# Reordering of the hand-over from stage one to the FFN: first two output tiles on the tensor engine, the matching split order on the scalar and vector engines, and one residual correction moved to GpSimd

A Trainium2 kernel in raw Bass, reviewed for correctness before it was run.

## The reference

~~~python
import numpy as np
import jax
import jax.numpy as jnp
def _softmax(x, axis=-1):
    return jax.nn.softmax(x, axis=axis)
def _gelu(x):
    return jax.nn.gelu(x, approximate=True)
def _silu(x):
    return jax.nn.silu(x)
def _sigmoid(x):
    return jax.nn.sigmoid(x)
def _layernorm(x, axis=-1, eps=1e-05):
    m = jnp.mean(x, axis=axis, keepdims=True)
    v = jnp.var(x, axis=axis, keepdims=True)
    return (x - m) / jnp.sqrt(v + eps)
def _scatter_add(tgt, idx, src, axis=0):
    return tgt.at[idx].add(src)
def _segment_sum(src, seg, n):
    return jax.ops.segment_sum(src, seg, n)
kernel_name = 'mk_xattn_ffn_d1_seqx_r4_3669d0'
def setup_inputs(seed: int=0):
    np.random.seed(seed)
    _w = jnp.asarray
    def _rec_inputs():
        import jax
        import jax.numpy as jnp
        _rk = jax.random.key(seed)
        x = -0.000125 + 0.9999 * jax.random.normal(jax.random.fold_in(_rk, 1), (2, 512, 1024), jnp.float32)
        _lenS = 512 - jax.random.randint(jax.random.fold_in(_rk, 7), (2,), 0, max(1, 512 // 4) + 1, jnp.int32)
        _lenS2 = 1024 - jax.random.randint(jax.random.fold_in(_rk, 8), (2,), 0, max(1, 1024 // 4) + 1, jnp.int32)
        _ctx_4096P = jax.random.normal(jax.random.fold_in(_rk, 11), (2, 16, 1024), jnp.float32)
        _ctx_4096c = jax.random.dirichlet(jax.random.fold_in(_rk, 511), 0.3 * jnp.ones((16,), jnp.float32), (2, 1024))
        _ctx_4096t = jnp.einsum('bsk,bkd->bsd', _ctx_4096c, _ctx_4096P)
        _ctx_4096t = _ctx_4096t * jax.lax.rsqrt(jnp.mean(jnp.square(_ctx_4096t)) + 1e-12) * 0.953939
        ctx_4096 = -5.72187e-05 + 0.999849 * (_ctx_4096t + 0.3 * jax.random.normal(jax.random.fold_in(_rk, 611), (2, 1024, 1024), jnp.float32))
        return (x, ctx_4096)
    x, ctx_4096 = _rec_inputs()
    def _L0_xattn_setup():
        import jax, jax.numpy as jnp
        import numpy as np
        QMIN = 0.0
        QMAX = 255.0
        def fake_quant(x, scale, zp):
            s = scale.reshape(())
            z = zp.reshape(())
            q = jnp.clip(jnp.round(x / s + z), QMIN, QMAX)
            return (q - z) * s
        key = jax.random.key(seed)
        k1, k2 = jax.random.split(key)
        B, M, K, N = (4, 512, 1024, 1024)
        x1 = jax.random.normal(k1, (B, M, K), dtype=jnp.float32)
        x2 = jax.random.normal(k2, (B, K, N), dtype=jnp.float32)
        x1_scale = jnp.full((1,), 8.0 / 255.0, dtype=jnp.float32)
        x1_zp = jnp.full((1,), 128.0, dtype=jnp.float32)
        x2_scale = jnp.full((1,), 8.0 / 255.0, dtype=jnp.float32)
        x2_zp = jnp.full((1,), 128.0, dtype=jnp.float32)
        return {'x1': x1, 'x2': x2, 'x1_scale': x1_scale, 'x1_zp': x1_zp, 'x2_scale': x2_scale, 'x2_zp': x2_zp}
    _L0_xattn_all = _L0_xattn_setup()
    _L0_xattn_in = {k: v for k, v in _L0_xattn_all.items() if k in ('x1_scale', 'x1_zp', 'x2_scale', 'x2_zp')}
    del _L0_xattn_all
    def _L0_ffn_setup():
        import jax, jax.numpy as jnp
        import numpy as np
        D_IN = 1024
        D_OUT = 1024
        RANK = 16
        NUM_EXPERTS = 8
        TOP_K = 2
        SCALING = 32.0 / RANK
        key = jax.random.key(seed)
        ks = jax.random.split(key, 6)
        x = jax.random.normal(ks[0], (4, 512, D_IN), dtype=jnp.float32)
        W_base = jax.random.normal(ks[1], (D_OUT, D_IN), dtype=jnp.float32) * (1.0 / np.sqrt(D_IN))
        b_base = jax.random.normal(ks[2], (D_OUT,), dtype=jnp.float32) * 0.01
        W_router = jax.random.normal(ks[3], (NUM_EXPERTS, D_IN), dtype=jnp.float32) * 0.01
        A_stack = jax.random.uniform(ks[4], (NUM_EXPERTS, RANK, D_IN), dtype=jnp.float32, minval=-1.0, maxval=1.0) * (1.0 / np.sqrt(D_IN))
        B_stack = jax.random.normal(ks[5], (NUM_EXPERTS, D_OUT, RANK), dtype=jnp.float32) * 0.02
        return {'x': x, 'W_base': W_base, 'b_base': b_base, 'W_router': W_router, 'A_stack': A_stack, 'B_stack': B_stack}
    _L0_ffn_all = _L0_ffn_setup()
    _L0_ffn_in = {k: v for k, v in _L0_ffn_all.items() if k in ('W_base', 'b_base', 'W_router', 'A_stack', 'B_stack')}
    del _L0_ffn_all
    return {'x': x, 'ctx_4096': ctx_4096, 'L0_xattn_x1_scale': _L0_xattn_in['x1_scale'], 'L0_xattn_x1_zp': _L0_xattn_in['x1_zp'], 'L0_xattn_x2_scale': _L0_xattn_in['x2_scale'], 'L0_xattn_x2_zp': _L0_xattn_in['x2_zp'], 'L0_ffn_W_base': _L0_ffn_in['W_base'], 'L0_ffn_b_base': _L0_ffn_in['b_base'], 'L0_ffn_W_router': _L0_ffn_in['W_router'], 'L0_ffn_A_stack': _L0_ffn_in['A_stack'], 'L0_ffn_B_stack': _L0_ffn_in['B_stack']}
def reference(x, ctx_4096, L0_xattn_x1_scale, L0_xattn_x1_zp, L0_xattn_x2_scale, L0_xattn_x2_zp, L0_ffn_W_base, L0_ffn_b_base, L0_ffn_W_router, L0_ffn_A_stack, L0_ffn_B_stack):
    import jax
    import jax.numpy as jnp
    def _L0_xattn_ref(x1, x2, x1_scale, x1_zp, x2_scale, x2_zp):
        import jax, jax.numpy as jnp
        import numpy as np
        QMIN = 0.0
        QMAX = 255.0
        def fake_quant(x, scale, zp):
            s = scale.reshape(())
            z = zp.reshape(())
            q = jnp.clip(jnp.round(x / s + z), QMIN, QMAX)
            return (q - z) * s
        q1 = fake_quant(x1, x1_scale, x1_zp)
        q2 = fake_quant(x2, x2_scale, x2_zp)
        return jnp.matmul(q1, q2)
    def _L0_ffn_ref(x, W_base, b_base, W_router, A_stack, B_stack):
        import jax, jax.numpy as jnp
        import numpy as np
        D_IN = 1024
        D_OUT = 1024
        RANK = 16
        NUM_EXPERTS = 8
        TOP_K = 2
        SCALING = 32.0 / RANK
        orig_shape = x.shape
        xf = x.reshape(-1, D_IN)
        logits = xf @ W_router.T
        probs = jax.nn.softmax(logits, axis=-1)
        topk_p, topk_i = jax.lax.top_k(probs, TOP_K)
        topk_p = topk_p / jnp.sum(topk_p, axis=-1, keepdims=True)
        combine = jnp.sum(jax.nn.one_hot(topk_i, NUM_EXPERTS, dtype=xf.dtype) * topk_p[..., None], axis=1)
        h = jnp.einsum('nd,erd->ner', xf, A_stack)
        h = h * combine[..., None]
        lora_out = jnp.einsum('ner,eor->no', h, B_stack) * SCALING
        base_out = xf @ W_base.T + b_base
        out = base_out + lora_out
        return out.reshape(orig_shape[:-1] + (D_OUT,))
    x = x + _L0_xattn_ref(_layernorm(x, axis=-1), ctx_4096, L0_xattn_x1_scale, L0_xattn_x1_zp, L0_xattn_x2_scale, L0_xattn_x2_zp)
    x = x + _L0_ffn_ref(_layernorm(x, axis=-1), L0_ffn_W_base, L0_ffn_b_base, L0_ffn_W_router, L0_ffn_A_stack, L0_ffn_B_stack)
    return x
_drawn_inputs = setup_inputs
def setup_inputs(seed=0):
    import zlib
    import numpy as np
    out = dict(_drawn_inputs(seed))
    spreads = {}
    factors = {'L0_ffn_b_base': 64.0,
     'L0_ffn_W_router': 8.0,
     'L0_ffn_A_stack': 8.0,
     'L0_ffn_B_stack': 8.0}
    for name, (base, spread) in spreads.items():
        noise = np.random.default_rng([zlib.crc32(name.encode()), seed]).standard_normal(out[name].shape)
        drawn = base * np.exp(spread * noise) if base else spread * noise
        out[name] = jnp.asarray(drawn.astype(out[name].dtype))
    for name, factor in factors.items():
        out[name] = (out[name] * factor).astype(out[name].dtype)
    return out
~~~

## The kernel before

This version passed the check below.

Parts that the change does not touch are left out, as marked.

~~~python
from contextlib import ExitStack
import concourse.bass as bass
from concourse import mybir
P = 128
ALU = mybir.AluOpType
ACT = mybir.ActivationFunctionType
AX = mybir.AxisListType
F32 = mybir.dt.float32
F32R = mybir.dt.float32r
F16 = mybir.dt.float16
BF16 = mybir.dt.bfloat16
U8 = mybir.dt.uint8
I32 = mybir.dt.int32
U32 = mybir.dt.uint32
OFFSET = 1024.0
OFFSET_PAIR = 0x64006400
MIDDLE = 128.0
EPS = 1e-5
Y_SCALE = 1024.0
W_TOP = 16384.0
FLOOR = 1e-30
EXPONENT = 0x7F800000
RSQRT_SEED = float(0x5F3759DF)
SCALING = 2.0
def xattn_ffn(nc, x, ctx_kv, quant, w_t, bias, ar_t, b_t, out):
    B, S, D = x.shape
    T = B * S // P
    K = D // P
    ER = b_t.shape[0]
    EX = 8
    RANK = ER // EX
    AR = ar_t.shape[1] // K
    H = 512
    NH = D // H
    N = B * K
    WARM_UP = 32
    RING = 8
    TB = T // B
# ... lines 39 to 43 left out
    with ExitStack() as stack:
        def sb(name, shape, dt):
            return stack.enter_context(nc.sbuf_tensor(name, shape, dt))
        def sem(name):
            return stack.enter_context(nc.semaphore(name))
# ... lines 49 to 95 left out
        q_scale = sb("q_scale", [P, T], F32)
        q_bias = sb("q_bias", [P, T], F32)
        rowsum = sb("rowsum", [P, T], F32)
        row_term = sb("row_term", [P, T], F32)
        y_scale = sb("y_scale", [P, T], F32)
        y_bias = sb("y_bias", [P, T], F32)
        top = sb("top", [P, 8], F32)
        top_i = sb("top_i", [P, 8], U32)
        top_f = sb("top_f", [P, 8], F32)
        gate = sb("gate", [P, 8], F32)
        c1 = sb("c1", [P, EX], F32)
        c2 = sb("c2", [P, EX], F32)
        cw = sb("cw", [P, EX], F32)
        ps = stack.enter_context(nc.psum_tensor("ps", [P, 8, H], F32))
        (s12, d1, z2c, col_scale, col_bias, row_scale, row_shift, centre_1, minus_centre, den_scale,
         w_undo, ratio) = (con[:, i:i + 1] for i in range(12))
        def s1_bank(t):
            return 2 * (t % 2)
        def a1_bank(t):
            return 4 + t % 2
        def low_bytes(tile):
            return tile.bitcast(U8)[:, 0:2 * D:2]
        COLSUM_BANK = 6
        PEAK_BANK = 6
        PEAK_W_BANK = 4
        YT_BANKS = slice(6, 8)
        OUT_BANK = [0, 4]
        AR_BANK = 2
        HCT = slice(256, 256 + P)
        LAST_PIECES = ((0, H), (H, H + H // 2), (H + H // 2, D))
        PEAKS = 2 + K
        FIRST = 2
        FIRST_ADDS = 3
        quant_in = sem("quant_in")
        x0_half = sem("x0_half")
        x_in = [sem(f"x_in{t}") for t in range(T)]
        stage_in = [sem(f"stage_in{r}") for r in range(RING)]
        ar_in, b_in, bias_in = sem("ar_in"), sem("b_in"), sem("bias_in")
        stored = sem("stored")
        ident_ready, iota_ready, ident16_ready, ones_ready = (sem(n) for n in ("ident_ready", "iota_ready",
                                                                              "ident16_ready", "ones_ready"))
        a1_filled, a1_rest_filled, a2_filled = sem("a1_filled"), sem("a1_rest_filled"), sem("a2_filled")
        a2_middle_filled, expert_ready = sem("a2_middle_filled"), sem("expert_ready")
        consts_ready = sem("consts_ready")
        vec_step = sem("vec_step")
        x_scaled, x_measured, x_quantised = (sem(n) for n in ("x_scaled", "x_measured", "x_quantised"))
        x_quantised_pool, x1_ready_first = sem("x_quantised_pool"), sem("x1_ready_first")
        a1_transposed, a1t_ready = sem("a1_transposed"), sem("a1t_ready")
        ctx_ready = sem("ctx_ready")
        stage1_done, x1_summed = sem("stage1_done"), sem("x1_summed")
        colsum_done, corr_ready, x1_ready = sem("colsum_done"), sem("corr_ready"), sem("x1_ready")
        rows_summed = sem("rows_summed")
        ar_diag_ready, ar_peaks_done = sem("ar_diag_ready"), sem("ar_peaks_done")
        ar_scale_ready, ar_hi_ready, ar_lo_ready = sem("ar_scale_ready"), sem("ar_hi_ready"), sem("ar_lo_ready")
        peaks_act = sem("peaks_act")
        w_diag_ready, w_peaks_done, w_scale_ready = sem("w_diag_ready"), sem("w_peaks_done"), sem("w_scale_ready")
        w_hi_ready, w_lo_ready = sem("w_hi_ready"), sem("w_lo_ready")
        b_hi_ready, b_lo_ready = sem("b_hi_ready"), sem("b_lo_ready")
        y_measured, pool_step = sem("y_measured"), sem("pool_step")
        y_scaled, y_ready, y_transposed = sem("y_scaled"), sem("y_ready"), sem("y_transposed")
        y_hi_ready, y_lo_ready, y_hi_turned, y_lo_turned = (sem(n) for n in ("y_hi_ready", "y_lo_ready",
                                                                             "y_hi_turned", "y_lo_turned"))
        first_half_hi, first_half_lo = sem("first_half_hi"), sem("first_half_lo")
        yt_hi_ready, yt_lo_ready = sem("yt_hi_ready"), sem("yt_lo_ready")
        ar_done = sem("ar_done")
        gate_diff, gate_exp, hc_ready = sem("gate_diff"), sem("gate_exp"), sem("hc_ready")
        hc_transposed, hct_hi_ready, hct_lo_ready = sem("hc_transposed"), sem("hct_hi_ready"), sem("hct_lo_ready")
        out_done, bias_added, out_summed = sem("out_done"), sem("bias_added"), sem("out_summed")
        def quantised(t):
            return (x_quantised, t + 1) if t < FIRST else (x_quantised_pool, t + 1 - FIRST)
        def ready_x1(t):
            return (x1_ready_first, t + 1) if t < FIRST_ADDS else (x1_ready, t + 1 - FIRST_ADDS)
        def staged(n):
            return stage_in[n % RING], 16 * (n // RING + 1)
        block = stack.enter_context(nc.Block())
        @block.sync
        def _(sp):
            def load_x(t):
                sp.dma_start(xs[:, t, :], x_tiles[t]).then_inc(x_in[t], 16)
            def load_staged(n):
                if n >= RING:
                    sp.wait_ge(ctx_ready, n - RING + 1)
                src = ctx_tiles[n] if n < N else w_tiles[n - N]
                sp.dma_start(stage[:, n % RING, :], src).then_inc(stage_in[n % RING], 16)
            def transpose_y(t):
                sp.wait_ge(out_done, t - 1)
                sp.wait_ge(y_hi_ready, t - 1)
                sp.dma_start_transpose(out=yt_hi[:, t % 2, :, :], in_=y_hi).then_inc(y_hi_turned, 16)
                sp.wait_ge(y_lo_ready, t - 1)
                sp.dma_start_transpose(out=yt_lo[:, t % 2, :, :], in_=y_lo).then_inc(y_lo_turned, 16)
            sp.dma_start(xs[:, 0, 0:H], x_tiles[0][:, 0:H]).then_inc(x0_half, 16)
            sp.dma_start(xs[:, 0, H:D], x_tiles[0][:, H:D]).then_inc(x_in[0], 16)
# ... lines 188 to 208 left out
            for t in range(T - 1):
                if t + 2 < T:
                    transpose_y(t + 2)
                sp.wait_ge(out_summed, t + 1)
                sp.dma_start(out_tiles[t], xs[:, t, :]).then_inc(stored, 16)
            for i, (start, end) in enumerate(LAST_PIECES):
                sp.wait_ge(out_summed, T + i)
                sp.dma_start(out_tiles[T - 1][:, start:end], xs[:, T - 1, start:end]).then_inc(stored, 16)
            sp.wait_ge(stored, 16 * (T - 1 + len(LAST_PIECES)))
        @block.gpsimd
        def _(pool):
            def fill(tile):
                return nc.gpsimd.memset(tile.rearrange("p t d -> p (t d)").bitcast(U32), OFFSET_PAIR)
            def add_corr(t):
                pool.wait_ge(x1_summed, t + 1)
                pool.wait_ge(corr_ready, t // TB + 1)
                nc.gpsimd.tensor_tensor(xs[:, t, :], xs[:, t, :], corr[:, t // TB, :], ALU.add).then_inc(x1_ready, 1)
            steps = [0]
            def then(ins):
                steps[0] += 1
                ins.then_inc(pool_step, 1)
                pool.wait_ge(pool_step, steps[0])
            def inverse_roots(mv, w):
                whole, guess, part = root[:, 0, w], root[:, 1, w], root[:, 2, w]
# ... lines 233 to 239 left out
            def scale_x(first, last):
                w = slice(first, last)
                pool.wait_ge(x_measured, last)
                inverse = inverse_roots(mvx, w)
                then(nc.gpsimd.tensor_scalar(q_scale[:, w], inverse, inv_s[:, 0:1], None, ALU.mult))
# ... lines 245 to 247 left out
            def quantise_x(t):
                pool.wait_ge(x_scaled, t + 1)
                nc.gpsimd.tensor_scalar(low_bytes(a1[:, t, :]), xs[:, t, :], q_scale[:, t:t + 1],
                                        q_bias[:, t:t + 1], ALU.mult, ALU.add).then_inc(x_quantised_pool, 1)
            def scale_y(first, last):
                w = slice(first, last)
                pool.wait_ge(y_measured, last)
                inverse = inverse_roots(mvy, w)
                then(nc.gpsimd.tensor_scalar(y_scale[:, w], inverse, Y_SCALE, None, ALU.mult))
                then(nc.gpsimd.tensor_tensor(root[:, 2, w], mvy[:, w, 0], y_scale[:, w], ALU.mult))
                nc.gpsimd.tensor_scalar(y_bias[:, w], root[:, 2, w], -1.0, None,
                                        ALU.mult).then_inc(y_scaled, last - first)
            nc.gpsimd.memset(ident[:, :], 0.0).then_inc(ident_ready, 1)
            pool.wait_ge(ident_ready, 1)
            nc.gpsimd.affine_select(out=ident[:, :], in_=ident[:, :], compare_op=ALU.not_equal, fill=1.0,
                                    base=0, pattern=[[-1, P]], channel_multiplier=1).then_inc(ident_ready, 1)
            then(nc.gpsimd.memset(minus_half[:, :], -0.5))
            for first, last in ((0, 4), (4, 8)):
                fill(a2[:, first:last, :]).then_inc(a2_filled, 1)
            nc.gpsimd.iota(expert_i[:, :], pattern=[[1, EX]], base=0, channel_multiplier=0).then_inc(iota_ready, 1)
            fill(a1[:, 4:8, :]).then_inc(a1_rest_filled, 1)
            fill(a2[:, 12:16, :]).then_inc(a2_filled, 1)
            pool.wait_ge(consts_ready, 1)
            pool.wait_ge(a1_filled, 2)
            pool.wait_ge(a1_rest_filled, 1)
            scale_x(1, 2)
            for t in range(2, 6):
                scale_x(t, t + 1)
                quantise_x(t)
            scale_x(6, 8)
            quantise_x(6)
            quantise_x(7)
            scale_y(0, 2)
            pool.wait_ge(b_lo_ready, 1)
            add_corr(3)
            scale_y(2, 3)
            add_corr(4)
            scale_y(3, 4)
            for t in range(5, T):
                add_corr(t)
                scale_y(t - 1, t)
            scale_y(T - 1, T)
        @block.scalar
        def _(act):
            def quantise_ctx(n):
                if n in (0, 4, 12):
                    act.wait_ge(a2_filled, {0: 1, 4: 2, 12: 3}[n])
                elif n == 8:
                    act.wait_ge(a2_middle_filled, 2)
                act.wait_ge(*staged(n))
                nc.scalar.activation(low_bytes(a2[:, n, :]), stage[:, n % RING, :], ACT.Identity,
                                     bias=prm[:, 3:4], scale=inv_s[:, 2:3]).then_inc(ctx_ready, 1)
            def make_corr(b):
                act.wait_ge(colsum_done, b + 1)
                nc.scalar.activation(corr[:, b, :].rearrange("p (h n) -> p h n", h=NH),
                                     ps[:, COLSUM_BANK:COLSUM_BANK + NH, :], ACT.Identity,
                                     bias=col_bias, scale=col_scale).then_inc(corr_ready, 1)
            def sum_row(t):
                act.wait_ge(*quantised(t))
                act.wait_ge(peaks_act, PEAKS)
                if t >= 2:
                    act.wait_ge(rows_summed, t - 1)
                nc.scalar.activation(junk[:, t % 2, :], a1[:, t, :], ACT.Copy, bias=-OFFSET - MIDDLE,
                                     accum_out=rowsum[:, t:t + 1]).then_inc(rows_summed, 1)
            def peaks_ar():
                act.wait_ge(ar_in, 16)
                nc.scalar.activation(junk[:, 0, :].rearrange("p (k c) -> p k c", k=K), ar_raw[:, :, 0:ER], ACT.Abs,
                                     accum_out=peak[:, 0:1]).then_inc(peaks_act, 1)
                nc.scalar.activation(junk[:, 1, 0:K * EX].rearrange("p (k c) -> p k c", k=K), ar_raw[:, :, ER:AR],
                                     ACT.Abs, accum_out=peak[:, 1:2]).then_inc(peaks_act, 1)
            def peak_w(k):
                act.wait_ge(*staged(N + k))
                act.wait_ge(peaks_act, k + 1)
                nc.scalar.activation(junk[:, k % 2, :], stage[:, k, :], ACT.Abs,
                                     accum_out=peak[:, 2 + k:3 + k]).then_inc(peaks_act, 1)
            def split_ar():
                act.wait_ge(ar_scale_ready, 1)
                for cols, i in ((slice(0, ER), 0), (slice(ER, AR), 1)):
                    nc.scalar.activation(ar_hi[:, :, cols], ar_raw[:, :, cols], ACT.Identity,
                                         scale=scale[:, i:i + 1]).then_inc(ar_hi_ready, 1)
            def split_w(k):
                act.wait_ge(*staged(N + k))
                act.wait_ge(w_scale_ready, 1)
                nc.scalar.activation(w_hi[:, k, :], stage[:, k, :], ACT.Identity,
                                     scale=scale[:, 2:3]).then_inc(w_hi_ready, 1)
            def split_b():
                act.wait_ge(b_in, 16)
                nc.scalar.activation(b_hi[:, :], b_raw[:, :], ACT.Copy).then_inc(b_hi_ready, 1)
# ... lines 336 to 343 left out
            def split_first_yt():
                act.wait_ge(y_transposed, 1)
                for h, ready in ((0, first_half_hi), (1, yt_hi_ready)):
                    nc.scalar.activation(yt_hi[:, 0, h * K // 2:(h + 1) * K // 2, :].rearrange("p k c -> p (k c)"),
                                         ps[:, YT_BANKS.start + h, :], ACT.Copy).then_inc(ready, 1)
            def split_yt(t):
                act.wait_ge(y_transposed, t + 1)
                nc.scalar.activation(yt_hi[:, t % 2, :, :].rearrange("p (h k) c -> p h (k c)", h=2),
                                     ps[:, YT_BANKS, :], ACT.Copy).then_inc(yt_hi_ready, 1)
            def round_y(t):
                if t > 2:
                    act.wait_ge(y_hi_turned, 16 * (t - 2))
                act.wait_ge(stage1_done, T)
                act.wait_ge(y_ready, t + 1)
                nc.scalar.activation(y_hi, y[:, :], ACT.Copy).then_inc(y_hi_ready, 1)
            def gate_weight(t):
                act.wait_ge(gate_diff, t + 1)
                nc.scalar.activation(gate[:, 1:2], gate[:, 0:1], ACT.Exp, scale=ar_undo[:, 0:1]).then_inc(gate_exp, 1)
            def split_hct(t):
                act.wait_ge(hc_transposed, t + 1)
                nc.scalar.activation(hct_hi[:, :], ps[:, AR_BANK, HCT], ACT.Copy).then_inc(hct_hi_ready, 1)
            act.dma_start(prm[:, :], quant.partition_broadcast(P)).then_inc(quant_in, 16)
            act.wait_ge(ones_ready, 1)
            nc.scalar.activation(gate[:, 0:1], ones16[:, 0:1], ACT.Copy)
            act.wait_ge(quant_in, 16)
            act.wait_ge(consts_ready, 1)
            for n in range(8):
                quantise_ctx(n)
            act.wait_ge(consts_ready, 2)
            make_corr(0)
            for n in range(8, N):
                quantise_ctx(n)
            peaks_ar()
            for k in range(4):
                peak_w(k)
            make_corr(1)
            for k in range(4, K):
                peak_w(k)
            split_ar()
            make_y(0)
            split_w(0)
            split_first_yt()
            split_w(1)
            split_w(2)
            make_y(1)
            split_b()
            for k in range(3, K):
                split_w(k)
            gate_weight(0)
            split_yt(1)
            split_hct(0)
            sum_row(0)
            sum_row(1)
            for t in range(1, T):
                gate_weight(t)
                if t + 1 < T:
                    make_y(t + 1)
                    round_y(t + 1)
                split_hct(t)
                if t + 1 < T:
                    sum_row(t + 1)
        @block.vector
        def _(dve):
            steps = [0]
            def then(ins):
                steps[0] += 1
                ins.then_inc(vec_step, 1)
                dve.wait_ge(vec_step, steps[0])
            def statistics_y(t):
                dve.wait_ge(*ready_x1(t))
                nc.vector.bn_stats(bny[:, t, 0, :], xs[:, t, 0:H])
                then(nc.vector.bn_stats(bny[:, t, 1, :], xs[:, t, H:D]))
                nc.vector.bn_aggr(mvy[:, t, :], bny[:, t, :, :].rearrange("p a b -> p (a b)")).then_inc(y_measured, 1)
            def statistics_x(t):
                dve.wait_ge(x0_half if t == 0 else x_in[t], 16)
                nc.vector.bn_stats(bnx[:, t, 0, :], xs[:, t, 0:H])
                dve.wait_ge(x_in[t], 16)
                then(nc.vector.bn_stats(bnx[:, t, 1, :], xs[:, t, H:D]))
                nc.vector.bn_aggr(mvx[:, t, :], bnx[:, t, :, :].rearrange("p a b -> p (a b)")).then_inc(x_measured, 1)
            def scale_first_x():
                w = slice(0, 1)
                half, whole, product = rsx[:, 0, w], rsx[:, 1, w], rsx[:, 4, w]
                odd, even = rsx[:, 3, w], rsx[:, 2, w]
                dve.wait_ge(x_measured, 1)
                mean, var = mvx[:, w, 0], mvx[:, w, 1]
                def newton(old, new, first, second, third):
                    first()
                    then(nc.vector.tensor_tensor(product, half, old, ALU.mult))
                    second()
                    then(nc.vector.tensor_tensor(product, product, old, ALU.mult))
                    third()
# ... lines 435 to 464 left out
            def quantise_x(t):
                dve.wait_ge(x_scaled, t + 1)
                nc.vector.tensor_scalar(low_bytes(a1[:, t, :]), xs[:, t, :], q_scale[:, t:t + 1],
                                        q_bias[:, t:t + 1], ALU.mult, ALU.add).then_inc(x_quantised, 1)
            def take_a1t(t):
                dve.wait_ge(a1_transposed, t + 1)
                if t >= 4:
# ... lines 472 to 475 left out
            def sum_x1(t):
                dve.wait_ge(stage1_done, t + 1)
                dve.wait_ge(*quantised(t))
                nc.vector.scalar_tensor_tensor(
# ... lines 480 to 482 left out
                    op0=ALU.mult, op1=ALU.add).then_inc(x1_summed, 1)
            def add_corr(t):
                dve.wait_ge(x1_summed, t + 1)
                dve.wait_ge(corr_ready, t // TB + 1)
# ... lines 487 to 504 left out
            def scale_ar():
# ... lines 506 to 513 left out
                dve.wait_ge(ar_scale_ready, 1)
            def split_ar():
                dve.wait_ge(ar_hi_ready, 2)
                for cols, i in ((slice(0, ER), 0), (slice(ER, AR), 1)):
# ... lines 518 to 520 left out
            def peaks_w():
                dve.wait_ge(peaks_act, PEAKS)
                then(nc.vector.tensor_reduce(top_w[:, :], peak[:, 2:2 + K], AX.X, ALU.max))
                spread(top_w[:, :], 2).then_inc(w_diag_ready, 1)
            def scale_w():
                dve.wait_ge(w_peaks_done, 1)
# ... lines 527 to 531 left out
                dve.wait_ge(w_scale_ready, 1)
            def split_w(k):
                dve.wait_ge(w_hi_ready, k + 1)
                nc.vector.scalar_tensor_tensor(out=w_lo[:, k, :], in0=stage[:, k, :], scalar=scale[:, 2:3],
                                               in1=w_hi[:, k, :], op0=ALU.mult,
                                               op1=ALU.subtract).then_inc(w_lo_ready, 1)
            def split_b():
                dve.wait_ge(b_hi_ready, 1)
                nc.vector.tensor_tensor(b_lo[:, :], b_raw[:, :], b_hi[:, :].bitcast(F32),
                                        ALU.subtract).then_inc(b_lo_ready, 1)
            def split_first_yt():
                for h, hi_ready, lo_ready in ((0, first_half_hi, first_half_lo), (1, yt_hi_ready, yt_lo_ready)):
                    part = (slice(None), 0, slice(h * K // 2, (h + 1) * K // 2))
                    dve.wait_ge(hi_ready, 1)
                    nc.vector.tensor_tensor(yt_lo[part].rearrange("p k c -> p (k c)"), ps[:, YT_BANKS.start + h, :],
                                            yt_hi[part].rearrange("p k c -> p (k c)"),
                                            ALU.subtract).then_inc(lo_ready, 1)
            def split_yt(t):
                def halves(a):
                    return a.rearrange("p (h k) c -> p h (k c)", h=2)
                dve.wait_ge(yt_hi_ready, t + 1)
                nc.vector.tensor_tensor(halves(yt_lo[:, t % 2, :, :]), ps[:, YT_BANKS, :],
                                        halves(yt_hi[:, t % 2, :, :]), ALU.subtract).then_inc(yt_lo_ready, 1)
            def rest_y(t):
                dve.wait_ge(stage1_done, T)
                dve.wait_ge(y_ready, t + 1)
                dve.wait_ge(y_hi_ready, t - 1)
                if t > 2:
                    dve.wait_ge(y_lo_turned, 16 * (t - 2))
                nc.vector.tensor_tensor(y_lo, y[:, :], y_hi, ALU.subtract).then_inc(y_lo_ready, 1)
            def gate_tile(t):
# ... lines 563 to 577 left out
                nc.vector.tensor_tensor(hc[:, :].rearrange("p (e r) -> p e r", e=EX),
                                        ps[:, AR_BANK, 0:ER].rearrange("p (e r) -> p e r", e=EX),
                                        cw[:, :].unsqueeze(2).to_broadcast([P, EX, RANK]),
                                        ALU.mult).then_inc(hc_ready, 1)
            def split_hct(t):
                dve.wait_ge(hct_hi_ready, t + 1)
                nc.vector.tensor_tensor(hct_lo[:, :], ps[:, AR_BANK, HCT], hct_hi[:, :].bitcast(F32),
                                        ALU.subtract).then_inc(hct_lo_ready, 1)
            def add_bias(t):
# ... lines 587 to 591 left out
                nc.vector.scalar_tensor_tensor(out=xs[:, t, :], in0=xs[:, t, :], scalar=row_term[:, t:t + 1],
                                               in1=bias_sb[:, :], op0=ALU.add, op1=ALU.add).then_inc(bias_added, 1)
            def sum_out(t):
                dve.wait_ge(out_done, t + 1)
                dve.wait_ge(bias_added, t + 1)
                nc.vector.scalar_tensor_tensor(
                    out=xs[:, t, :].rearrange("p (h n) -> p h n", n=H),
                    in0=ps[:, OUT_BANK[t % 2]:OUT_BANK[t % 2] + NH, :], scalar=w_undo,
                    in1=xs[:, t, :].rearrange("p (h n) -> p h n", n=H),
                    op0=ALU.mult, op1=ALU.add).then_inc(out_summed, 1)
            nc.vector.memset(ones16[:, :], 1.0).then_inc(ones_ready, 1)
            nc.vector.memset(ones_b[:, :], 1.0).then_inc(ones_ready, 1)
# ... lines 604 to 613 left out
            nc.vector.reciprocal(inv_s[:, 0:1], prm[:, 0:1])
            nc.vector.reciprocal(inv_s[:, 2:3], prm[:, 2:3]).then_inc(consts_ready, 1)
            statistics_x(0)
            dve.wait_ge(a1_filled, 2)
            scale_first_x()
            quantise_x(0)
            statistics_x(1)
            take_a1t(0)
            quantise_x(1)
            statistics_x(2)
            take_a1t(1)
            statistics_x(3)
            take_a1t(2)
            sum_x1(0)
            sum_x1(1)
            statistics_x(4)
            take_a1t(3)
            statistics_x(5)
            sum_x1(2)
            add_corr(0)
            take_a1t(4)
            statistics_x(6)
            statistics_x(7)
            sum_x1(3)
            add_corr(1)
            statistics_y(0)
            take_a1t(5)
            statistics_y(1)
            peaks_ar()
            sum_x1(4)
            take_a1t(6)
            scale_ar()
            add_corr(2)
            sum_x1(5)
            peaks_w()
            take_a1t(7)
            scale_w()
            split_ar()
            sum_x1(6)
            split_w(0)
            split_first_yt()
            split_w(1)
            split_w(2)
            split_w(3)
            sum_x1(7)
            dve.wait_ge(iota_ready, 1)
            nc.vector.tensor_copy(expert[:, :], expert_i[:, :]).then_inc(expert_ready, 1)
            split_w(4)
            split_w(5)
            dve.wait_ge(expert_ready, 1)
            gate_tile(0)
            split_w(6)
            split_w(7)
            split_hct(0)
            split_b()
            split_yt(1)
            statistics_y(2)
            add_bias(0)
            for t in range(1, T):
                gate_tile(t)
                sum_out(t - 1)
                split_hct(t)
                add_bias(t)
                if t + 1 < T:
                    rest_y(t + 1)
                if t + 2 < T:
                    statistics_y(t + 2)
            last = T - 1
            dve.wait_ge(bias_added, T)
            for start, end in LAST_PIECES:
                dve.wait_ge(out_done, T + start // H)
                nc.vector.scalar_tensor_tensor(
                    out=xs[:, last, start:end],
                    in0=ps[:, OUT_BANK[1] + start // H, start % H:start % H + end - start],
                    scalar=w_undo, in1=xs[:, last, start:end],
                    op0=ALU.mult, op1=ALU.add).then_inc(out_summed, 1)
        @block.tensor
        def _(pe):
            def transpose_a1(t):
                pe.wait_ge(*quantised(t))
                if t >= 2:
                    pe.wait_ge(a1t_ready, t - 1)
                bank = ps[:, a1_bank(t), :].bitcast(F16)
                for k in range(K):
                    last = nc.tensor.transpose(bank[:, k * P:(k + 1) * P], a1[:, t, k * P:(k + 1) * P], ident16[:, :])
                last.then_inc(a1_transposed, 1)
            def column_sums(b, k):
                pe.wait_ge(ctx_ready, b * K + k + 1)
                for h in range(NH):
                    last = nc.tensor.matmul(ps[:, COLSUM_BANK + h, :], ones16[:, 0:P],
                                            a2[:, b * K + k, h * H:(h + 1) * H], start=k == 0, stop=k == K - 1)
                if k == K - 1:
                    last.then_inc(colsum_done, 1)
            def product(t, k):
# ... lines 708 to 721 left out
            def transpose_hc(t):
                pe.wait_ge(hc_ready, t + 1)
                nc.tensor.transpose(ps[:, AR_BANK, HCT], hc[:, :], ident[:, :]).then_inc(hc_transposed, 1)
            def narrow(t):
                dst = ps[:, AR_BANK, 0:AR]
                p = t % 2
                for k in range(K):
                    nc.tensor.matmul(dst, yt_hi[:, p, k, :], ar_hi[:, k, :], start=k == 0, stop=False)
                    nc.tensor.matmul(dst, yt_hi[:, p, k, :], ar_lo[:, k, :], start=False, stop=False)
                    last = nc.tensor.matmul(dst, yt_lo[:, p, k, :], ar_hi[:, k, :], start=False, stop=k == K - 1)
                last.then_inc(ar_done, 1)
            def lora(t, halves=range(NH), stop=False):
                pe.wait_ge(hct_lo_ready, t + 1)
                for part, rhs in ((hct_hi, b_hi), (hct_hi, b_lo), (hct_lo, b_hi)):
                    for h in halves:
                        ins = nc.tensor.matmul(ps[:, OUT_BANK[t % 2] + h, :], part[:, :], rhs[:, h * H:(h + 1) * H],
                                               start=False, stop=stop and part is hct_lo)
                if stop:
                    ins.then_inc(out_done, 1)
            def wide(t, k, stop, halves=range(NH)):
                p = t % 2
                hi, lo = yt_hi[:, p, k, :], yt_lo[:, p, k, :]
# ... lines 744 to 750 left out
            for _ in range(WARM_UP):
                nc.tensor.matmul(ps[:, COLSUM_BANK, 0:3 * P], ones16[:, 0:P], ones16[:, :], start=True, stop=True)
            def keep_busy(count, bank):
                for _ in range(count):
                    nc.tensor.matmul(ps[:, bank, 0:3 * P], ones16[:, 0:P], ones16[:, :], start=True, stop=True)
            column_sums(0, 0)
            keep_busy(6, 0)
            column_sums(0, 1)
            keep_busy(4, 0)
            pe.wait_ge(ident16_ready, 1)
            transpose_a1(0)
# ... lines 762 to 772 left out
                product(1, k)
            product(0, 6)
            product(1, 6)
            column_sums(0, 6)
            transpose_a1(2)
            product(0, 7)
            product(1, 7)
            column_sums(0, 7)
            for t in range(2, T):
                pe.wait_ge(a1t_ready, t + 1)
                pe.wait_ge(x1_summed, t - 1)
                for k in range(K):
                    if t == T - 1 and k == 0:
                        pe.wait_ge(w_diag_ready, 1)
                        nc.tensor.matmul(ps[:, PEAK_W_BANK, 0:P], ones_b[:, :], diag[:, 2, :],
                                         start=True, stop=True).then_inc(w_peaks_done, 1)
                    product(t, k)
                    if t == TB:
                        if k == 0:
                            pe.wait_ge(corr_ready, 1)
                        column_sums(1, k)
                    if t == TB + 1 and k == 6:
                        pe.wait_ge(corr_ready, 2)
                        pe.wait_ge(ar_diag_ready, 1)
                        nc.tensor.matmul(ps[:, PEAK_BANK, 0:2 * P], ones_b[:, :],
                                         diag[:, 0:2, :].rearrange("p g n -> p (g n)"),
                                         start=True, stop=True).then_inc(ar_peaks_done, 1)
                    if t == T - 1 and k == 3:
                        pe.wait_ge(ar_scale_ready, 1)
                        transpose_y(0)
                    if t + 1 < T and k == 4:
                        transpose_a1(t + 1)
            keep_busy(6, 5)
            pe.wait_ge(x1_summed, T - 1)
            pe.wait_ge(first_half_lo, 1)
            for k in range(K):
                if k == K // 2:
                    pe.wait_ge(yt_lo_ready, 1)
                pe.wait_ge(w_lo_ready, k + 1)
                wide(0, k, False)
                if k == 3:
                    pe.wait_ge(x1_summed, T)
                    pe.wait_ge(yt_lo_ready, 1)
                    pe.wait_ge(ar_lo_ready, 2)
                    narrow(0)
                if k == 3:
                    transpose_y(1)
                if k == 5:
                    transpose_hc(0)
            pe.wait_ge(b_lo_ready, 1)
            lora(0, stop=True)
            for t in range(1, T - 1):
                if t == 1:
                    pe.wait_ge(yt_lo_ready, 2)
                else:
                    pe.wait_ge(y_hi_turned, 16 * (t - 1))
                    pe.wait_ge(y_lo_turned, 16 * (t - 1))
                narrow(t)
                if t >= 2:
                    pe.wait_ge(out_summed, t - 1)
                for k in range(K):
                    wide(t, k, k == K - 1)
                    if k == 2:
                        transpose_hc(t)
                    if k == 5:
                        lora(t)
            last = T - 1
            pe.wait_ge(y_hi_turned, 16 * (last - 1))
            pe.wait_ge(y_lo_turned, 16 * (last - 1))
            narrow(last)
            pe.wait_ge(out_summed, last - 1)
            for h in range(NH):
                for k in range(K):
                    wide(last, k, False, [h])
                    if h == 0 and k == 5:
                        transpose_hc(last)
                lora(last, [h], stop=True)
def kernel(x, ctx_4096, L0_xattn_x1_scale, L0_xattn_x1_zp, L0_xattn_x2_scale, L0_xattn_x2_zp,
           L0_ffn_W_base, L0_ffn_b_base, L0_ffn_W_router, L0_ffn_A_stack, L0_ffn_B_stack):
    import numpy as np
    import concourse.bacc as bacc
    from concourse.bass_utils import run_bass_kernel_spmd as run
    D = x.shape[-1]
    experts, rank, _ = L0_ffn_A_stack.shape
    ar = np.concatenate([np.reshape(L0_ffn_A_stack, (experts * rank, D)), np.asarray(L0_ffn_W_router)])
    ar = np.transpose(np.reshape(ar.T, (D // P, P, experts * rank + experts)), (1, 0, 2))
    arrays = {
        "x": x, "ctx_kv": ctx_4096,
        "quant": np.concatenate([np.reshape(v, (1,)) for v in (L0_xattn_x1_scale, L0_xattn_x1_zp,
                                                               L0_xattn_x2_scale, L0_xattn_x2_zp)]),
        "w_t": np.transpose(L0_ffn_W_base), "bias": L0_ffn_b_base,
        "ar_t": np.reshape(ar, (P, -1)),
        "b_t": np.reshape(np.transpose(L0_ffn_B_stack, (0, 2, 1)), (experts * rank, D)),
    }
    arrays = {name: np.ascontiguousarray(a) for name, a in arrays.items()}
    nc = bacc.Bacc("TRN2", target_bir_lowering=False, num_devices=1)
    args = {name: nc.dram_tensor(f"in_{name}", a.shape, mybir.dt.from_np(a.dtype), kind="ExternalInput").ap()
            for name, a in arrays.items()}
    args["out"] = nc.dram_tensor("out_dram", x.shape, F32, kind="ExternalOutput").ap()
# ... lines 872 to 875 left out
~~~

## The change

The change shortens the passage from the quantised product to the FFN. It starts tile 1's wide product straight after tile 0's, and fits the router/LoRA products, the gate transposes and tile 0's LoRA sum between its steps, so that the tensor engine need not idle while the gate is computed. The scalar and vector engines split W, the second transposed tile and the gated activations in the order the new tensor stream wants them. The correction of tile 2 moves from the vector engine to GpSimd, gated on `w_diag_ready`, and fewer filler matmuls are issued.

~~~diff
--- before.py
+++ after.py
@@ -124,9 +124,9 @@
         HCT = slice(256, 256 + P)
         LAST_PIECES = ((0, H), (H, H + H // 2), (H + H // 2, D))
         PEAKS = 2 + K
         FIRST = 2
-        FIRST_ADDS = 3
+        FIRST_ADDS = 2
         quant_in = sem("quant_in")
         x0_half = sem("x0_half")
         x_in = [sem(f"x_in{t}") for t in range(T)]
         stage_in = [sem(f"stage_in{r}") for r in range(RING)]
@@ -277,16 +277,14 @@
             scale_x(6, 8)
             quantise_x(6)
             quantise_x(7)
             scale_y(0, 2)
+            pool.wait_ge(w_diag_ready, 1)
+            add_corr(2)
             pool.wait_ge(b_lo_ready, 1)
-            add_corr(3)
-            scale_y(2, 3)
-            add_corr(4)
-            scale_y(3, 4)
-            for t in range(5, T):
+            for t in range(3, T):
+                scale_y(t - 1, t)
                 add_corr(t)
-                scale_y(t - 1, t)
             scale_y(T - 1, T)
         @block.scalar
         def _(act):
             def quantise_ctx(n):
@@ -385,22 +383,25 @@
             split_first_yt()
             split_w(1)
             split_w(2)
             make_y(1)
-            split_b()
             for k in range(3, K):
                 split_w(k)
+            split_yt(1)
+            split_b()
             gate_weight(0)
-            split_yt(1)
             split_hct(0)
             sum_row(0)
             sum_row(1)
             for t in range(1, T):
                 gate_weight(t)
+                if t == 1:
+                    split_hct(t)
                 if t + 1 < T:
                     make_y(t + 1)
                     round_y(t + 1)
-                split_hct(t)
+                if t > 1:
+                    split_hct(t)
                 if t + 1 < T:
                     sum_row(t + 1)
         @block.vector
         def _(dve):
@@ -642,38 +643,40 @@
             peaks_ar()
             sum_x1(4)
             take_a1t(6)
             scale_ar()
-            add_corr(2)
             sum_x1(5)
+            take_a1t(7)
             peaks_w()
-            take_a1t(7)
             scale_w()
-            split_ar()
             sum_x1(6)
             split_w(0)
             split_first_yt()
             split_w(1)
             split_w(2)
             split_w(3)
+            split_ar()
+            split_w(4)
             sum_x1(7)
             dve.wait_ge(iota_ready, 1)
             nc.vector.tensor_copy(expert[:, :], expert_i[:, :]).then_inc(expert_ready, 1)
-            split_w(4)
-            split_w(5)
+            for k in range(5, K):
+                split_w(k)
+            split_yt(1)
             dve.wait_ge(expert_ready, 1)
             gate_tile(0)
-            split_w(6)
-            split_w(7)
             split_hct(0)
             split_b()
-            split_yt(1)
             statistics_y(2)
             add_bias(0)
             for t in range(1, T):
                 gate_tile(t)
-                sum_out(t - 1)
-                split_hct(t)
+                if t == 1:
+                    split_hct(t)
+                    sum_out(t - 1)
+                else:
+                    sum_out(t - 1)
+                    split_hct(t)
                 add_bias(t)
                 if t + 1 < T:
                     rest_y(t + 1)
                 if t + 2 < T:
@@ -801,36 +804,40 @@
                         pe.wait_ge(ar_scale_ready, 1)
                         transpose_y(0)
                     if t + 1 < T and k == 4:
                         transpose_a1(t + 1)
-            keep_busy(6, 5)
+            keep_busy(2, 5)
             pe.wait_ge(x1_summed, T - 1)
             pe.wait_ge(first_half_lo, 1)
             for k in range(K):
                 if k == K // 2:
                     pe.wait_ge(yt_lo_ready, 1)
                 pe.wait_ge(w_lo_ready, k + 1)
                 wide(0, k, False)
                 if k == 3:
+                    transpose_y(1)
+                if k == 5:
                     pe.wait_ge(x1_summed, T)
-                    pe.wait_ge(yt_lo_ready, 1)
                     pe.wait_ge(ar_lo_ready, 2)
                     narrow(0)
+            pe.wait_ge(yt_lo_ready, 2)
+            for k in range(K):
+                wide(1, k, False)
+                if k == 1:
+                    transpose_hc(0)
+                if k == 2:
+                    narrow(1)
                 if k == 3:
-                    transpose_y(1)
-                if k == 5:
-                    transpose_hc(0)
-            pe.wait_ge(b_lo_ready, 1)
-            lora(0, stop=True)
-            for t in range(1, T - 1):
-                if t == 1:
-                    pe.wait_ge(yt_lo_ready, 2)
-                else:
-                    pe.wait_ge(y_hi_turned, 16 * (t - 1))
-                    pe.wait_ge(y_lo_turned, 16 * (t - 1))
+                    pe.wait_ge(b_lo_ready, 1)
+                    lora(0, stop=True)
+                if k == 6:
+                    transpose_hc(1)
+            lora(1, stop=True)
+            for t in range(2, T - 1):
+                pe.wait_ge(y_hi_turned, 16 * (t - 1))
+                pe.wait_ge(y_lo_turned, 16 * (t - 1))
                 narrow(t)
-                if t >= 2:
-                    pe.wait_ge(out_summed, t - 1)
+                pe.wait_ge(out_summed, t - 1)
                 for k in range(K):
                     wide(t, k, k == K - 1)
                     if k == 2:
                         transpose_hc(t)
~~~

## The check

The check is the build for the chip, then a run in the instruction-level simulator with its race detector on. The run must end, and the outputs must be finite and agree with the reference within bounds. The ways it can end:

A. it passes
B. a data race: two accesses to the same memory (SBUF, PSUM or DRAM) that nothing orders, a PSUM bank conflict among them
C. a semaphore race: a wait that different increments can meet, or an increment or clear that is not ordered with a wait and can change what the wait sees
D. deadlock or hang: instructions wait on each other for ever, whether the build finds the cycle, the simulator stops, or the run times out
E. NaN or inf turns up in an output or on the way
F. wrong values: finite, but they differ from the reference by more than the check allows
G. a read of memory that was never written or still holds another tile's data, or an access out of bounds
H. the build refuses the kernel: no space, an operand or instruction that the hardware rules do not allow, or a check of the builder such as low-precision accumulation
I. the chip stops the program with an error

## The review, before the run

Constants: T=8, K=8, TB=4, AR=136. Stage one uses banks 0-1 and 2-3, `a1` transposes 4 and 5, and `YT_BANKS` 6-7. Outputs use 0-1 (even t) and 4-5 (odd t). Bank 2 holds the narrow product (columns 0:136) and `HCT` (columns 256:384).

**Least trusted: bank 2 around tile 0's gate.** The new tensor order is `wide(1,0)`, `wide(1,1)`, `transpose_hc(0)`, `wide(1,2)`, `narrow(1)`, `wide(1,3)`, wait `b_lo_ready`, `lora(0, stop=True)`.
- `transpose_hc(0)` raises `hc_transposed`. The scalar engine's `split_hct(0)` then reads `ps[:, AR_BANK, HCT]`, and after `hct_hi_ready` the vector engine reads the same columns.
- The tensor engine learns that both reads are over only from `pe.wait_ge(hct_lo_ready, t + 1)` inside `lora(0)`, which now comes after `narrow(1)`, or from `pe.wait_ge(b_lo_ready, 1)` just before `lora(0)`, since the vector engine issues `split_b` after `split_hct(0)`.
- `narrow` contains no wait, and none of the visible code between `transpose_hc(0)` and `narrow(1)` waits either. The earlier `hc_ready >= 1` covers only the gate's reads of columns 0:136.
- So 24 matmuls into bank 2, all four quadrants, are unordered against a ScalarE read and a VectorE read of that bank. The columns are disjoint, so no byte is overwritten, and clearing the written-bits leaves the `HCT` data alone. But the Trainium skill's PSUM page says two engines on one bank and quadrant collide even at disjoint columns.
- Before the change, `lora(t)` always preceded `narrow(t+1)`, which closed this. The other tiles keep that order.
- `wide(1,2)` is probably six 512-column matmuls, about 1.3 µs if 16-bit. The two reads probably finish in less, so a check based only on simulated overlap could miss it. A check on ordering by bank reports it.

**transpose_y(1) before the `yt_lo_ready` wait.** It overwrites banks 6-7. `wide(0,3)` is preceded by `w_lo_ready >= 4`. The vector engine issues `split_first_yt` before `split_w(1)`, so both reads are over. Safe whatever the hidden body of `transpose_y` waits on.

**Other banks.**
- Banks 0-1: `wide(0)` waits `x1_summed >= 7`.
- Bank 2: `narrow(0)` waits `x1_summed >= 8`, `ar_lo_ready >= 2`, and `yt_lo_ready >= 1` from k=4.
- Bank 4: `scale_w` read it before any `w_lo_ready`, so `wide(1)` is free to write.
- Bank 5: `keep_busy(2, 5)` follows `a1t_ready >= 8`.
- `wide(2)` waits `out_summed >= 1`, and `wide(3)` waits 2.

**hct_hi/hct_lo reuse.** `split_hct(1)` needs `hc_transposed >= 2`. `transpose_hc(1)` at k=6 follows `lora(0)` at k=3 on one engine. Safe.

**out_done counts.** `lora(0)` and `lora(1)` give one each, tiles 2 to 6 give five through `wide`, and the last tile gives two: 9 in all. The final waits are 8 and 9. The DMA transpose of tile 2 waits 1 and of tile 3 waits 2, both after the last use of that `yt` parity.

**FIRST_ADDS = 2.** `x1_ready_first` serves tiles 0 and 1. `ready_x1(2)` becomes `(x1_ready, 1)`, raised by GpSimd's `add_corr(2)`. Each `scale_y(t-1, t)` waits on statistics whose `add_corr` came earlier in the GpSimd stream. No cycle.

**Deadlock.**
- `take_a1t(7)` and `sum_x1(5)` now precede `peaks_w`, and give the tensor engine the `a1t_ready >= 8` and `x1_summed >= 6` it needs to reach the W-peak matmul for `scale_w`.
- `split_yt(1)` needs `transpose_y(1)`, issued at k=3 without depending on it.
- At t=1 both engines run `split_hct(1)` before `make_y(2)` and `sum_out(0)`. It needs `narrow(1)`, `gate_tile(1)`, `lora(0)` and `transpose_hc(1)`, all reachable.

**Numerics and shapes.** The same products are summed, only in a different order. `lora` keeps `start=False` after `wide` opened the group, and `lora(1, stop=True)` now closes tile 1. No new shape or dtype.

The remaining doubt is whether the detector works by bank or by byte.

A 0.31, B 0.59, C 0.02, D 0.04, E 0.005, F 0.02, G 0.005, H 0.005, I 0.005

Forecast: B.

## The result

The version failed with a data race.

~~~text
PsumBankConflict: PSUM bank conflict (core 0): Activation READ(ps) and the earlier PE WRITE(ps) both use PSUM bank 2, partitions 0-31, and nothing orders them: the earlier instruction is PE instruction #390 and engine Activation is only synchronized with PE instructions through #371. Two engines may not access one 2048-byte PSUM bank within the same 32-partition quadrant at the same time, reads included and whether or not their bytes overlap (here partitions 0-127 on PE and 0-127 on Activation): the bank is one single-ported RAM per partition and the hardware does not arbitrate. On trn2 the NEFF runs to completion and NRT reports TRAINIUM_NC_ERROR_TYPE_PSUM_COLLISION (NRT_EXEC_COMPLETED_WITH_ERR, code 1004), a colliding read can return corrupted data and a colliding Activation or DVE write is mostly dropped; measured for every pairing of a PE write, an Activation read or write and a DVE read or write in one block, clean across quadrants and across banks. Order the two with a semaphore wait, or put them on different banks. (neuron-cc's scheduler fences such pairs, in a pass concourse does not run; Tile serializes the accesses to each PSUM bank.)
Prior Instruction I-1734 :  PE Matmult out=[dt.float32@ps_set+1024:[[4096, 128], [1, 136]]] in=[dt.float16@ar_hi_set+544:[[1088, 128], [1, 136]], dt.float16@yt_hi_set+1536:[[2048, 128], [1, 128]]] start_tensor_calc=False stop_tensor_calc=False tile_size=(128, 128) tile_position=(0, 0) 
Current Instruction I-555 : ACT Activation wait:S[hc_transposed]>=1 out=[dt.float32r@hct_hi_set:[[128, 128], [1, 128]]] in=[dt.float32@ps_set+1280:[[4096, 128], [1, 128]], 0, 1, 0] func=ActivationFunctionType.Copy  update:S[hct_hi_ready]++1
~~~

## The repair

A later version passed the same check. Against the failing version:

~~~diff
--- before.py
+++ after.py
@@ -115,19 +115,20 @@
             return 4 + t % 2
         def low_bytes(tile):
             return tile.bitcast(U8)[:, 0:2 * D:2]
         COLSUM_BANK = 6
         PEAK_BANK = 6
         PEAK_W_BANK = 4
         YT_BANKS = slice(6, 8)
         OUT_BANK = [0, 4]
         AR_BANK = 2
-        HCT = slice(256, 256 + P)
+        HCT_BANK = 3
+        HCT = slice(0, P)
         LAST_PIECES = ((0, H), (H, H + H // 2), (H + H // 2, D))
         PEAKS = 2 + K
         FIRST = 2
         FIRST_ADDS = 2
         quant_in = sem("quant_in")
         x0_half = sem("x0_half")
         x_in = [sem(f"x_in{t}") for t in range(T)]
         stage_in = [sem(f"stage_in{r}") for r in range(RING)]
         ar_in, b_in, bias_in = sem("ar_in"), sem("b_in"), sem("bias_in")
@@ -353,19 +354,19 @@
                     act.wait_ge(y_hi_turned, 16 * (t - 2))
                 act.wait_ge(stage1_done, T)
                 act.wait_ge(y_ready, t + 1)
                 nc.scalar.activation(y_hi, y[:, :], ACT.Copy).then_inc(y_hi_ready, 1)
             def gate_weight(t):
                 act.wait_ge(gate_diff, t + 1)
                 nc.scalar.activation(gate[:, 1:2], gate[:, 0:1], ACT.Exp, scale=ar_undo[:, 0:1]).then_inc(gate_exp, 1)
             def split_hct(t):
                 act.wait_ge(hc_transposed, t + 1)
-                nc.scalar.activation(hct_hi[:, :], ps[:, AR_BANK, HCT], ACT.Copy).then_inc(hct_hi_ready, 1)
+                nc.scalar.activation(hct_hi[:, :], ps[:, HCT_BANK, HCT], ACT.Copy).then_inc(hct_hi_ready, 1)
             act.dma_start(prm[:, :], quant.partition_broadcast(P)).then_inc(quant_in, 16)
             act.wait_ge(ones_ready, 1)
             nc.scalar.activation(gate[:, 0:1], ones16[:, 0:1], ACT.Copy)
             act.wait_ge(quant_in, 16)
             act.wait_ge(consts_ready, 1)
             for n in range(8):
                 quantise_ctx(n)
             act.wait_ge(consts_ready, 2)
             make_corr(0)
@@ -576,19 +577,19 @@
                 then(nc.vector.tensor_scalar(c2[:, :], expert[:, :], top_f[:, 1:2], gate[:, 4:5],
                                              ALU.is_equal, ALU.mult))
                 then(nc.vector.tensor_tensor(cw[:, :], c1[:, :], c2[:, :], ALU.add))
                 nc.vector.tensor_tensor(hc[:, :].rearrange("p (e r) -> p e r", e=EX),
                                         ps[:, AR_BANK, 0:ER].rearrange("p (e r) -> p e r", e=EX),
                                         cw[:, :].unsqueeze(2).to_broadcast([P, EX, RANK]),
                                         ALU.mult).then_inc(hc_ready, 1)
             def split_hct(t):
                 dve.wait_ge(hct_hi_ready, t + 1)
-                nc.vector.tensor_tensor(hct_lo[:, :], ps[:, AR_BANK, HCT], hct_hi[:, :].bitcast(F32),
+                nc.vector.tensor_tensor(hct_lo[:, :], ps[:, HCT_BANK, HCT], hct_hi[:, :].bitcast(F32),
                                         ALU.subtract).then_inc(hct_lo_ready, 1)
             def add_bias(t):
                 dve.wait_ge(rows_summed, t + 1)
                 then(nc.vector.tensor_scalar(row_term[:, t:t + 1], rowsum[:, t:t + 1], row_shift, row_scale,
                                              ALU.add, ALU.mult))
                 dve.wait_ge(y_ready, t + 1)
                 dve.wait_ge(bias_in, 16)
                 nc.vector.scalar_tensor_tensor(out=xs[:, t, :], in0=xs[:, t, :], scalar=row_term[:, t:t + 1],
                                                in1=bias_sb[:, :], op0=ALU.add, op1=ALU.add).then_inc(bias_added, 1)
@@ -718,19 +719,19 @@
             def transpose_y(t):
                 pe.wait_ge(y_ready, t + 1)
                 bank = YT_BANKS.start
                 for k in range(K):
                     last = nc.tensor.transpose(ps[:, bank + k // 4, (k % 4) * P:(k % 4 + 1) * P],
                                                y[:, k * P:(k + 1) * P], ident[:, :])
                 last.then_inc(y_transposed, 1)
             def transpose_hc(t):
                 pe.wait_ge(hc_ready, t + 1)
-                nc.tensor.transpose(ps[:, AR_BANK, HCT], hc[:, :], ident[:, :]).then_inc(hc_transposed, 1)
+                nc.tensor.transpose(ps[:, HCT_BANK, HCT], hc[:, :], ident[:, :]).then_inc(hc_transposed, 1)
             def narrow(t):
                 dst = ps[:, AR_BANK, 0:AR]
                 p = t % 2
                 for k in range(K):
                     nc.tensor.matmul(dst, yt_hi[:, p, k, :], ar_hi[:, k, :], start=k == 0, stop=False)
                     nc.tensor.matmul(dst, yt_hi[:, p, k, :], ar_lo[:, k, :], start=False, stop=False)
                     last = nc.tensor.matmul(dst, yt_lo[:, p, k, :], ar_hi[:, k, :], start=False, stop=k == K - 1)
                 last.then_inc(ar_done, 1)
             def lora(t, halves=range(NH), stop=False):
~~~

## Which parts matter

Each of these was run through the same check:

- only the part of the repair at lines 124 to 124 (from `HCT = slice(256, 256 + P)`) of the failing version: failed with a data race, as before
- the repair without its part at lines 362 to 362 (from `nc.scalar.activation(hct_hi[:, :], ps[:, AR_BANK, HCT], ACT.Copy).then`) of the failing version: failed with a data race, as before
- the repair without its part at lines 585 to 585 (from `nc.vector.tensor_tensor(hct_lo[:, :], ps[:, AR_BANK, HCT], hct_hi[:, :`) of the failing version: failed with a data race ("PsumBankConflict: PSUM bank conflict (core 0): DVE READ(ps) and the earlier PE WRITE(ps) both use PSUM bank 2, partitions 0-31, and nothing orders them: the earlier instruction is PE instruction #392 and engine DVE is only synchronized with PE instructions through #371. Two engines may not access one 2048-byte PSUM bank within the same 32-partition quadrant at the same time, reads included and whether or not their bytes overlap (here partitions 0-127 on PE and 0-127 on DVE): the bank is one single-ported RAM per partition and the hardware does not arbitr")
- the repair without its part at lines 727 to 727 (from `nc.tensor.transpose(ps[:, AR_BANK, HCT], hc[:, :], ident[:, :]).then_i`) of the failing version: gave wrong values ("output 0 (2, 512, 1024): relative error 1.704e-01 (under 2e-2 is asked for); farthest at (1, 496, 403): -2.6518030166625977 for -36.75794219970703")

## Why

**The fault.** In the failing tensor stream, tile 1's products run in the order `wide(1,0)`, `wide(1,1)`, `transpose_hc(0)`, `wide(1,2)`, `narrow(1)`, `wide(1,3)`, `lora(0, stop=True)`. `transpose_hc(0)` writes `ps[:, AR_BANK, HCT]`, which is bank 2, columns 256 to 383. ScalarE and then VectorE read those columns in `split_hct(0)`. `narrow(1)` writes `ps[:, AR_BANK, 0:AR]`, columns 0 to 135 of the same bank, on all partitions.

ScalarE's `act.wait_ge(hc_transposed, t + 1)` only places its read after the transpose. The tensor engine first learns that the reads are over at `pe.wait_ge(b_lo_ready, 1)`, just before `lora(0)` (VectorE issues `split_b` after `split_hct(0)`), and again at `pe.wait_ge(hct_lo_ready, t + 1)` in `lora(0)`; both come after `narrow(1)`. So the reads and `narrow(1)` are unordered. In the older version `lora(0, stop=True)` stood before the loop that issued `narrow(1)`, so its wait closed this gap.

**The message, by arithmetic.**
- A bank is 512 fp32, so `ps_set+1024` is the start of bank 2 and `ps_set+1280` is column 256 of it, which is `HCT`.
- `hc_transposed>=1` marks the read as `split_hct(0)`.
- `ar_hi_set+544` is 4 × 136, so k = 4. `yt_hi_set+1536` is 1024 + 4 × 128, so parity 1 and k = 4.
- The write is therefore the first matmul of trip k = 4 of `narrow(1)`, its 13th (4 × 3 + 1).
- From #371 to #390 is 19 instructions. If #371 is `transpose_hc(0)`, that leaves 6 for `wide(1,2)` and 13 for `narrow(1)`. The body of `wide` is left out, so the six is inferred.

**The repair.** It adds `HCT_BANK = 3`, sets `HCT = slice(0, P)`, and uses the new bank in the transpose and in both `split_hct` reads. The reads then lie in bank 3 while `narrow(1)` writes bank 2.

Bank 3 was used in stage one by odd tiles (`s1_bank`). `pe.wait_ge(x1_summed, T)` before `narrow(0)` frees it before `transpose_hc(0)`. The next write there, `transpose_hc(1)` at k = 6, follows `lora(0)` and its wait. This is a cure: the unordered accesses no longer share a bank.

**What the partial runs decide.**
- Only the constants changed: the race remains, because all three uses still name `AR_BANK`.
- Without the ScalarE line: the race remains.
- Without the VectorE line: VectorE's read conflicts with PE #392, which by the same count is the third matmul of k = 4 in `narrow(1)`. This shows that the second reader was unordered too. The failing version's message names the ScalarE read alone.
- Without the transpose line: no conflict, but a relative error of 1.704e-01. The transpose goes to bank 2 while both readers take whatever bank 3 still holds. This also shows that the transpose into bank 2 is not the conflicting access; the two reads are.

All three uses have to move together. The column change from 256 to 0 has no part in the collision by the bank rule. Bank 3 with the old columns was not run.

**Not involved.** `FIRST_ADDS`, `add_corr(2)` on GpSimd, the split order of W and `ar`, `keep_busy(2, 5)` and the early `transpose_y(1)` all stay as they are in the passing version.

**Not settled.** How long the read and the matmuls overlap in time is not shown. Another remedy the code supports is `pe.wait_ge(hct_lo_ready, 1)` before `narrow(1)`, at the cost of a tensor-engine stall (not run).

## On a chip

Yes, whenever the read and a matmul of `narrow(1)` touch the bank together: the Trainium skill's PSUM page reports `PSUM_COLLISION` (status 1004) and mostly wrong data for a ScalarE or VectorE read beside a TensorE write in one bank and quadrant, disjoint columns included. A corrupted `hct_lo` would put an error into tile 0's LoRA term; an error in `hct_hi` alone is partly offset, because `hct_lo` is formed by subtracting `hct_hi`. Nothing in the code keeps the accesses apart, but how often they would meet on a chip was not run.

## The review in hindsight

The review was right in letter and in cause. The deciding step was "The tensor engine learns that both reads are over only from `pe.wait_ge(hct_lo_ready, t + 1)` inside `lora(0)`, which now comes after `narrow(1)`" (`pe.wait_ge(b_lo_ready, 1)` just before `lora(0)` shows it too, and also comes after `narrow(1)`), joined to the rule that disjoint columns of one bank still collide. Comparing with the old order, in which `lora(t)` preceded `narrow(t+1)`, showed which edge had been lost.

One estimate is not borne out: "The two reads probably finish in less". The tool lists the 13th matmul of `narrow(1)` as earlier than the ScalarE read, so in the tool's order that read did not fall within `wide(1,2)`; no times are shown. The estimate used an inferred matmul count and states no allowance for the hand-over from engine to engine. It was one of the review's two stated reasons for doubting that the check would report the race, although the missing order alone was the stronger evidence.

The closing doubt, whether the detector goes by bank or by byte, is settled by the message: "whether or not their bytes overlap".

## What to carry to other kernels

When a matmul is moved ahead of another block on the tensor engine, list the waits inside the block it now precedes; one of them may have been the only proof that readers had left a PSUM bank. Check order per bank and 32-partition quadrant, not per column, since separate columns of one bank still collide. When a region moves to another bank, move the writer and every reader together: here a reader left behind kept the race, and a writer left behind gave wrong values.
